# A change to a kernel

A Trainium2 kernel in raw Bass. Each change is traced through the code before it is run; then its result is given, and at the end why.

## The inputs

From the reference program:

~~~python
kernel_name = 'mk_hybrid_d1_jaxref_r8_4f3e2b'
~~~

The reference program's inputs, by name, type and shape:

~~~text
L0_attn_a_x: float32 [2, 1024, 128]
L0_attn_a_Wq1: float32 [128, 128]
L0_attn_a_Wq2: float32 [128, 128]
L0_attn_a_Wk1: float32 [128, 128]
L0_attn_a_Wk2: float32 [128, 128]
L0_attn_a_Wv: float32 [128, 256]
L0_attn_a_Wc: float32 [256, 128]
L0_attn_a_lq1: float32 [16, 8]
L0_attn_a_lk1: float32 [16, 8]
L0_attn_a_lq2: float32 [16, 8]
L0_attn_a_lk2: float32 [16, 8]
L0_attn_b_Wq: float32 [128, 1024]
L0_attn_b_Wk: float32 [128, 1024]
L0_attn_b_Wv: float32 [128, 1024]
L0_attn_b_Wo: float32 [1024, 128]
L0_attn_b_Wa: float32 [128, 16]
L0_attn_b_ba: float32 [16]
L0_ffn_router_w: float32 [8, 128]
L0_ffn_w_gate: float32 [8, 128, 512]
L0_ffn_w_up: float32 [8, 128, 512]
L0_ffn_w_down: float32 [8, 512, 128]
~~~

## The kernel

This version passes the check below. Parts that the changes do not touch are left out, as marked.

~~~python
import math
from contextlib import ExitStack
import concourse.bass as bass
from concourse import mybir
F32 = mybir.dt.float32
BF16 = mybir.dt.bfloat16
U32 = mybir.dt.uint32
ALU = mybir.AluOpType
ACT = mybir.ActivationFunctionType
AX = mybir.AxisListType
P = 128
LAMBDA_INIT = 0.8 - 0.6 * math.exp(-0.3 * (2 - 1))
# ... lines 13 to 18 left out
    def __init__(self, eng, sem, base=0):
        self.eng, self.sem, self.n, self.base = eng, sem, 0, base
    def link(self, ins):
        self.n += 1
        ins.then_inc(self.sem, 1)
        self.eng.wait_ge(self.sem, self.base + self.n)
def from_(t, lo):
    return not isinstance(t, int) or t >= lo
# ... lines 27 to 29 left out
def layer_norm(nc, tag, X, XN, XNT, ident, NT, x_loaded=None, on_pool=None, on_pe=None, on_sync=None,
               tp=None, on_dve=None):
    with ExitStack() as ctx:
# ... lines 33 to 45 left out
        block = ctx.enter_context(nc.Block())
        if on_pool is not None:
            @block.gpsimd
            def _(pool):
                on_pool()
        if on_sync is not None:
            @block.sync
            def _(sp):
                on_sync(sp)
        @block.vector
        def _(dve):
            chain = Chain(dve, dve_step)
            if on_dve is not None:
                on_dve()
            for t in range(NT):
                if x_loaded is not None and t % 4 == 0:
                    dve.wait_ge(x_loaded[t // 4], 16)
                last = nc.vector.bn_stats(stats[:, t, :], X[:, t, :])
            chain.link(last)
            for t in range(NT):
                last = nc.vector.bn_aggr(mv[:, t, :], stats[:, t, :])
            chain.link(last)
            nc.vector.tensor_scalar_add(ve[:], mv[:, :, 1], LN_EPS).then_inc(var_ready, 1)
            dve.wait_ge(sd_ready, 1)
            chain.link(nc.vector.reciprocal(rstd[:], sd[:]))
            for t in range(NT):
                nc.vector.tensor_scalar(XN[:, t, :], X[:, t, :], mv[:, t, 0:1], rstd[:, t:t + 1],
                                        ALU.subtract, ALU.mult).then_inc(xn_ready, 1)
        @block.scalar
        def _(act):
            act.wait_ge(var_ready, 1)
            nc.scalar.activation(sd[:], ve[:], ACT.Sqrt).then_inc(sd_ready, 1)
            for q in range(NT // 4):
                act.wait_ge(tp_ready, q + 1)
                nc.scalar.activation(XNT[:, q * 512:(q + 1) * 512], tp[:, q % 2, :], ACT.Copy).then_inc(tp_free, 1)
        @block.tensor
        def _(pe):
            for t in range(NT):
                q = t // 4
                if t % 4 == 0 and q >= 2:
                    pe.wait_ge(tp_free, q - 1)
                pe.wait_ge(xn_ready, t + 1)
                last = nc.tensor.transpose(tp[:, q % 2, (t % 4) * P:(t % 4 + 1) * P], XN[:, t, :], ident[:])
                if t % 4 == 3:
                    last.then_inc(tp_ready, 1)
                if on_pe is not None and t % 4 == 3 and q:
                    pe.wait_ge(tp_free, q)
                    for j in range(4 * q - 4, 4 * q):
                        on_pe(j)
            if on_pe is not None:
                pe.wait_ge(tp_free, NT // 4)
                for j in range(NT - 4, NT):
                    on_pe(j)
def diff_attention(nc, X, W3, ident, identb, io, scratch, load_next):
    NB, NTOK, D, H, HS = 2, 1024, 128, 16, 8
    NT = NB * NTOK // P
    KB = NTOK // P
    G = NB * H // 2
    U = 4
    VW = 32
# ... lines 106 to 111 left out
    with ExitStack() as ctx:
        def sb(name, shape, dt=F32):
            return ctx.enter_context(nc.sbuf_tensor(name, shape, dt))
        def sem(name):
            return nc.alloc_semaphore(name)
# ... lines 117 to 138 left out
        with ExitStack() as c2:
            XNT = c2.enter_context(nc.sbuf_tensor("a_XNT", [P, NT * P], F32))
# ... lines 141 to 143 left out
            WV = c2.enter_context(nc.sbuf_tensor("a_WV", [P, 2 * P], F32))
            LQ = c2.enter_context(nc.sbuf_tensor("a_LQ", [P, 4, H, HS], F32))
# ... lines 146 to 156 left out
            with ExitStack() as c3:
                XN = c3.enter_context(nc.sbuf_tensor("a_XN", [P, NT, D], F32))
                vpad = nc.alloc_semaphore("a_vpad")
                rows_set = nc.alloc_semaphore("a_rows_set")
# ... lines 161 to 170 left out
                def fill_rows():
                    nc.gpsimd.memset(maskb[:], 0.0).then_inc(mask_zero, 1)
                    nc.gpsimd.wait_ge(mask_zero, 1)
                    nc.gpsimd.affine_select(out=maskb[:], in_=maskb[:], compare_op=ALU.is_ge, fill=NEG, base=0,
                                            pattern=[[0, 4], [-1, P]], channel_multiplier=1).then_inc(rows_set, 1)
# ... lines 176 to 189 left out
            with nc.Block() as block:
                @block.tensor
                def _(pe):
                    pe.wait_ge(w_loaded, 16 * 9)
                    pe.wait_ge(w_turned, 1)
                    for n, (att, qk, b, c) in enumerate(items):
                        if n >= 3:
                            pe.wait_ge(rest_ready, n - 2)
                        nc.tensor.matmul(pp[:, n % 3, :], WP[:, 2 * att + qk, :],
                                         XNT[:, b * NTOK + c * 512:b * NTOK + c * 512 + 512],
                                         start=True, stop=True).then_inc(qk_ready, 1)
                        t = n
                        if t >= 2:
                            pe.wait_ge(v_free, t - 1)
                        nc.tensor.matmul(pv[:, t % 2, 0:2 * P], XNT[:, t * P:(t + 1) * P], WV[:],
                                         start=True, stop=True).then_inc(v_ready, 1)
                @block.scalar
                def _(act):
                    act.wait_ge(lsum_ready, 1)
                    nc.scalar.activation(le[:], ls[:], ACT.Exp).then_inc(lexp_ready, 1)
                    for n in range(len(items) + 1):
                        if n < len(items):
                            act.wait_ge(qk_ready, n + 1)
                            nc.scalar.activation(part_of(n, 0), pp[:, n % 3, :], ACT.Copy).then_inc(p0_ready, 1)
                        if n:
                            act.wait_ge(rest_ready, n)
                            nc.scalar.activation(part_of(n - 1, 1), rest[:, (n - 1) % 3, :], ACT.Copy)\
                              .then_inc(p1_ready, 1)
# ... lines 218 to 244 left out
                def _(pool):
                    for n in range(len(items)):
                        pool.wait_ge(p1_ready, n + 1)
                        nc.gpsimd.tensor_tensor(part_of(n, 2), rest[:, n % 3, :], part_of(n, 1),
                                                ALU.subtract).then_inc(p2_ready, 1)
                @block.sync
                def _(sp):
                    sp.wait_ge(rows_set, 1)
                    for dst, src in ((identx, identb), (maskx, maskb)):
                        for base in HALF:
                            sp.dma_start(dst[64 - base:128 - base], src[base:base + 64]).then_inc(turned_over, 16)
                    for n, (att, qk, b, c) in enumerate(items):
                        if c == 0:
                            continue
                        sp.wait_ge(p2_ready, n + 1)
                        for part in range(3):
                            dst = QK[qk, part, :, b * 8:(b + 1) * 8, :, att, :]
                            sp.dma_start(dst.rearrange("d g h n -> d (g h) n"), parts[:, n // 2, part])\
                              .then_inc(parts_stored[b], 16)
                        if n == len(items) // 2 + 3:
                            sp.wait_ge(parts_stored[0], NSTORED)
                            load_operands(sp, 0, 0)
        with ExitStack() as c2:
# ... lines 268 to 279 left out
            s2_done, exp_done, mask_done, pv_done, pv_free = map(
# ... lines 281 to 324 left out
            with nc.Block() as block:
                @block.sync
                def _(sp):
                    sp.wait_ge(const_s, 1)
                    def m_store(g):
                        sp.wait_ge(s1_free, slot_of["turn", g, 0] + 1)
                        for a, base in enumerate(HALF):
                            for t in range(2):
                                sp.dma_start(QS[base + KR + t:base + KR + t + 1, g % NQ]
                                             .rearrange("o h (k q) -> o (h k) q", q=P),
                                             mrow[2 * KB * a:2 * KB * (a + 1), t]).then_inc(m_rows, 16)
                    load_operands(sp, 1, 1)
                    load_operands(sp, 2, 2)
                    sp.wait_ge(parts_stored[1], NSTORED)
                    m_store(0)
                    for g in range(1, G):
                        m_store(g)
                        if g + 2 < G:
                            sp.wait_ge(s2_done, g * N2 * U)
                            load_operands(sp, g + 2, (g + 2) % NQ)
                @block.tensor
                def _(pe):
                    def max_slot(n):
                        kind, g, i = slots[n]
# ... lines 349 to 351 left out
                        if kind == "turn":
                            pe.wait_ge(m_part, g + 1)
                            nc.tensor.transpose(S1[0:U * KB, b, 0, 0:P], mxc[:], ident[:]).then_inc(s1_done, 1)
# ... lines 355 to 383 left out
                    def score_pair(g, i, h):
                        s, pieces = g % NQ, t2[i]
                        for a, base in enumerate(HALF):
                            j = (g * N2 + i) * U + 2 * h + a
                            if j >= 3:
                                pe.wait_ge(exp_done, j - 2)
# ... lines 390 to 394 left out
                    def value_step(g, n, part):
# ... lines 396 to 409 left out
                        if part == 0:
# ... lines 411 to 415 left out
                            pe.wait_ge(exp_done, (g * N2 + step + 1) * U)
# ... lines 417 to 448 left out
                def _(act):
                    for b in range(NB):
                        act.wait_ge(parts_stored[b], NSTORED)
                    def sums_out(g, c):
                        act.wait_ge(pv_done, g * N2 + (N2 if c else END0 + 1))
                        nc.scalar.activation(OT[:, g, c * 512:(c + 1) * 512], PV[:], ACT.Copy).then_inc(pv_free, 1)
                    for n in range(G * N2):
                        g, i = divmod(n, N2)
                        for u in range(U):
# ... lines 458 to 461 left out
                            nc.scalar.activation(PB[:, j % NPB, :], S2[:, j % 3, :], ACT.Exp, scale=SC).then_inc(exp_done, 1)
# ... lines 463 to 468 left out
                def _(pool):
                    for g in range(G):
                        for i, k in masked:
                            n = g * N2 + i
                            pool.wait_ge(exp_done, (n + 1) * U)
                            first, col = n * U % NPB, t2[i][k][3]
                            tri = PB[:, first:first + U, col:col + P]
                            nc.gpsimd.affine_select(out=tri, in_=tri, compare_op=ALU.is_ge, fill=0.0, base=0,
                                                    pattern=[[0, U], [1, P]], channel_multiplier=-1).then_inc(mask_done, 1)
# ... lines 478 to 522 left out
        with ExitStack() as c2:
            def sb2(name, shape, dt=F32):
                return c2.enter_context(nc.sbuf_tensor(name, shape, dt))
# ... lines 526 to 534 left out
            TP = c2.enter_context(nc.psum_tensor("TP", [P, 16, 2, 2, 32], F32))
# ... lines 536 to 543 left out
            with nc.Block() as block:
                @block.sync
                def _(sp):
                    sp.dma_start(WC[:], io["Wc"].rearrange("(k p) n -> p k n", p=P)).then_inc(wc_loaded, 16)
                    load_next(sp)
# ... lines 549 to 582 left out
                def _(act):
                    for k in range(NP + 4):
                        _, p1, p2, _, p4, _ = stages(k)
                        if p2 is not None:
                            act.wait_ge(var_ready, p2 + 1)
                            nc.scalar.activation(sd[:, p2 % NB2], var[:, p2 % NB2], ACT.Sqrt).then_inc(sd_ready, 1)
                        if p4 is not None:
                            act.wait_ge(yt_done, p4 + 1)
                            nc.scalar.activation(ynT[:], YT[:], ACT.Copy).then_inc(ynt_ready, 1)
                        if p1 is not None:
                            act.wait_ge(yc_ready, p1 + 1)
                            nc.scalar.activation(sq[:, p1 % NB2], yc[:, p1 % NB2], ACT.Square).then_inc(sq_ready, 1)
                @block.gpsimd
                def _(pool):
                    def over_values(ap):
                        return ap.unsqueeze(3).to_broadcast([P, 16, 2, 16])
                    for k in range(NP + 3):
# ... lines 600 to 612 left out
                        if p0 is not None:
                            b = p0 % NB2
                            pool.wait_ge(tp_free, 2 * p0 + 2)
                            nc.gpsimd.tensor_tensor(y1[:, b], y1[:, b], y2[:, b], ALU.subtract).then_inc(y_ready, 1)
# ... lines 617 to 657 left out
class Router:
    E, TOPK, FF = 8, 2, 512
    NT = 16
    SLOTS = NT * TOPK + E - 1
def load_experts(nc, sp, W3, RW, io, loaded):
    E, FF = Router.E, Router.FF
# ... lines 664 to 671 left out
def moe(nc, tag, X, W3, RW, ident, io, scratch, experts_loaded, prefetch, store=None):
    E, FF, NT, SLOTS = Router.E, Router.FF, Router.NT, Router.SLOTS
    FK = FF // P
    NTOK, ROWS = NT * P, 2 * NT * P
# ... lines 676 to 681 left out
    with ExitStack() as ctx:
        def sb(name, shape, dt=F32):
            return ctx.enter_context(nc.sbuf_tensor(f"{tag}_{name}", shape, dt))
        def ps(name, shape):
            return ctx.enter_context(nc.psum_tensor(f"{tag}_{name}", shape, F32))
# ... lines 687 to 690 left out
        XN, XNT = sb("XN", [P, NT, P]), sb("XNT", [P, NT * P])
# ... lines 692 to 701 left out
        tiles, ends, base = (sb(k, [P, E]) for k in ("tiles", "ends", "base"))
# ... lines 703 to 713 left out
        XT, YP, LB = (ps(k, [P, 512]) for k in ("XT", "YP", "LB"))
# ... lines 715 to 736 left out
        with nc.Block() as block:
            @block.sync
            def _(sp):
                for q in range(NQ):
                    sp.wait_ge(xn_ready, TQ * q + TQ)
                    sp.dma_start(XD[q * TQ * P:(q + 1) * TQ * P, :].rearrange("(t p) d -> p t d", p=P), XN[:, quarter(q), :])\
                      .then_inc(xn_stored, 16)
                prefetch(sp)
                results_in(sp, 0)
                if store is not None:
                    for q in range(NQ):
                        sp.wait_ge(summed, q + 1)
                        store(sp, q)
            @block.gpsimd
            def _(pool):
# ... lines 752 to 763 left out
                nc.gpsimd.affine_select(out=tri[:], in_=tri[:], compare_op=ALU.is_gt, fill=0.0, base=0,
                                        pattern=[[1, P]], channel_multiplier=-1).then_inc(const_r, 1)
# ... lines 766 to 789 left out
            def _(pe):
# ... lines 791 to 834 left out
                def x_turn(s):
# ... lines 836 to 838 left out
                    nc.tensor.transpose(XT[:, 0:P], xs[:, s % XB], ident[:]).then_inc(xt_done, 1)
# ... lines 840 to 868 left out
            def _(act):
# ... lines 870 to 872 left out
                def turned_copy(q):
                    act.wait_ge(tp_done, q + 1)
                    nc.scalar.activation(XNT[:, q * 512:(q + 1) * 512], GP[:, q % 2, :], ACT.Copy).then_inc(tp_copied, 1)
# ... lines 876 to 884 left out
                nc.scalar.activation(far_exp[:], far[:], ACT.Exp).then_inc(far_exp_ready, 1)
                def x_copy(s):
                    act.wait_ge(xt_done, s + 1)
                    nc.scalar.activation(xt[:, s % 2], XT[:, 0:P], ACT.Copy).then_inc(xt_copied, 1)
# ... lines 889 to 917 left out
            def _(dve):
# ... lines 919 to 927 left out
                def normalise(q):
                    dve.wait_ge(sd_ready, q + 1)
                    chain.link(nc.vector.reciprocal(rstd[:, quarter(q)], sd[:, quarter(q)]))
                    for t in range(TQ * q, TQ * q + TQ):
                        nc.vector.tensor_scalar(XN[:, t, :], X[:, t, :], mv[:, t, 0:1], rstd[:, t:t + 1],
                                                ALU.subtract, ALU.mult).then_inc(xn_ready, 1)
# ... lines 934 to 960 left out
                nc.vector.tensor_tensor(far[:], top[:, :, 1], top[:, :, 0], ALU.subtract).then_inc(far_ready, 1)
# ... lines 962 to 984 left out
                nc.vector.tensor_scalar(marks[:, :, 1], marks[:, :, 2], iop[:, 0:1], None, ALU.mult).then_inc(marked, 1)
# ... lines 986 to 992 left out
                nc.vector.tensor_scalar(source[:], token[:], float(P), 0.0, ALU.subtract, ALU.max).then_inc(sourced, 1)
# ... lines 994 to 1009 left out
                def gate(s):
                    dve.wait_ge(silu_done, s + 1)
                    dve.wait_ge(u_done, s + 1)
                    nc.vector.tensor_tensor(hs[:, s % 2], gs[:, s % 2], UP[:, s % 2], ALU.mult).then_inc(h_ready, 1)
# ... lines 1014 to 1023 left out
                for q in range(NQ):
                    dve.wait_ge(gathered[q][0], 16)
                    for t in range(TQ * q, TQ * q + TQ):
                        last = nc.vector.scalar_tensor_tensor(out=X[:, t, :], in0=GB[:, q, 0, t % TQ],
                                                              scalar=wts[:, 0, t:t + 1], in1=X[:, t, :], op0=ALU.mult,
                                                              op1=ALU.add)
                    last.then_inc(first_added, 1)
                    dve.wait_ge(weighted, TQ * q + TQ)
# ... lines 1032 to 1038 stand in the diff
    EPS, SHIFT = 1e-6, 2.0
    with ExitStack() as ctx:
        def sb(name, shape, dt=F32):
            return ctx.enter_context(nc.sbuf_tensor("d_" + name, shape, dt))
        def sem(name):
            return nc.alloc_semaphore("d_" + name)
        XNT = sb("XNT", [P, NT * P])
# ... lines 1046 to 1117 stand in the diff
            ins = nc.tensor.matmul(ZP[:, t * H:(t + 1) * H], XNT[:, t * P:(t + 1) * P], WA[:], start=True, stop=True)
            if t == NT - 1:
                ins.then_inc(z_done, 1)
# ... lines 1121 to 1126 stand in the diff
                    nc.tensor.matmul(PA[:, bank, :], xc[:, b], W[:, c * 512:(c + 1) * 512], start=True, stop=True)\
                      .then_inc(proj_done, 1)
                def keys(n, b):
                    pe.wait_ge(xc_ready, n + 1)
                    for c in range(2):
                        if from_(n, 1):
                            pe.wait_ge(elu_done, n * 4 + (c - 1))
                        project_natural(b, c, WK, c)
                def values(n, b, c):
                    pe.wait_ge(elu_done, n * 4 + (c + 1))
                    project_natural(b, c, WV, c)
# ... lines 1138 to 1144 left out
                def keys_turn(n, b, c):
                    if c:
                        pe.wait_ge(kt_copied, n * 2 + 1)
                    else:
# ... lines 1149 to 1151 left out
                        elif n == 1:
                            pe.wait_ge(kt_copied, 2)
# ... lines 1154 to 1157 left out
                def outputs_turn(t, c):
                    if c:
                        pe.wait_ge(yt_copied, t * 2 + 1)
                    else:
                        pe.wait_ge(yn_done, t + 1)
                        pe.wait_ge(kt_copied, t * 2 + 4 if not isinstance(t, int) or t < NT - 1 else 2 * NT)
                    for j in range(4):
                        hp = 4 * c + j
                        last = nc.tensor.transpose(TR[:, j], YN[:, hp * P:(hp + 1) * P], ident[:])
                    last.then_inc(yt_done, 1)
                def project_out(t, half_updates):
                    pe.wait_ge(yt_copied, t * 2 + 2)
                    pe.wait_ge(supd_done, half_updates)
# ... lines 1171 to 1194 stand in the diff
                        pe.wait_ge(comb_done, t * 4 + i)
                    if from_(t, 1) and i % 2 == 0:
                        pe.wait_ge(supd_done, t * 2 + (i // 2 - 1))
                    for j in range(2):
                        hp = 2 * i + j
                        last = nc.tensor.matmul(OX[:, 2 * j * VW:2 * (j + 1) * VW], QT[:, b, hp, :],
                                                S[:, hp].rearrange("p h v -> p (h v)"), start=True, stop=True)
                    last.then_inc(inter_done, 1)
                def within_chunk(t, b, i):
# ... lines 1204 to 1210 stand in the diff
                    if c == 0:
                        pe.wait_ge(ks_done, t + 1)
                        if from_(t, 1):
                            pe.wait_ge(supd_done, t * 2)
                    elif from_(t, 1):
# ... lines 1216 to 1218 left out
                    for j in range(4):
                        for h in range(2):
                            hh = 2 * (4 * c + j) + h
                            last = nc.tensor.matmul(SU[64 * h:64 * h + 64, j * VW:(j + 1) * VW],
                                                    KS[:, b, hh * DH:(hh + 1) * DH], V1[:, b, hh, :],
# ... lines 1224 to 1233 stand in the diff
                        scores(t, b, i + 1)
                    elif not last:
                        scores(t + 1, 1 - b, 0)
# ... lines 1237 to 1258 left out
                        project_out(t - 1, t * 2 + 1)
                keys(0, 0)
                pe.wait_ge(la_ready, 1)
# ... lines 1262 to 1283 stand in the diff
                over_pairs(pe, 2, NT - 1, step)
                step(NT - 1, (NT - 1) % 2, last=True)
                for c in range(2):
# ... lines 1287 to 1289 left out
            @block.scalar
            def _(act):
                def exp_(n, k, j):
# ... lines 1293 to 1301 stand in the diff
                        act.wait_ge(intra_done, (n - 1) * 4)
                        act.wait_ge(su_done, (n - 1) * 2)
                    nc.scalar.activation(V1[:, b, 8 * c:8 * c + 8, 0:DH], PA[:, c].rearrange("p (h v) -> p h v", v=DH),
                                         ACT.Copy).then_inc(v_done, 1)
                def kt_copy(n, b, c):
# ... lines 1307 to 1330 stand in the diff
                    n, nb = t + 1, 1 - b
                    exp_decay(t, b, 1)
                    if not last:
# ... lines 1334 to 1348 left out
                nc.scalar.activation(ez[:], mz[:], ACT.Exp).then_inc(ez_ready, 1)
                act.wait_ge(ez1_ready, 1)
                nc.scalar.activation(lz[:], ez[:], ACT.Ln).then_inc(lz_ready, 1)
# ... lines 1352 to 1355 left out
                act.wait_ge(l_ready, 1)
                nc.scalar.activation(eL[:], L[:], ACT.Exp).then_inc(e_ready, 1)
                act.wait_ge(rem_ready, 1)
                nc.scalar.activation(wk[:], rem[:], ACT.Exp).then_inc(e_ready, 1)
                tp = TP[:, 0:NT * H].rearrange("p (t k h) -> p t k h", t=NT, h=2)
                for h in range(2):
                    q = slice(64 * h, 64 * h + 64)
                    nc.scalar.activation(dec[q], tp[q, :, :, h], ACT.Exp).then_inc(e_ready, 1)
# ... lines 1364 to 1374 stand in the diff
                over_pairs(act, 2, NT - 1, step)
                step(NT - 1, (NT - 1) % 2, last=True)
                yt_copy(NT - 1, 0)
                yt_copy(NT - 1, 1)
            @block.gpsimd
            def _(pool):
# ... lines 1381 to 1394 stand in the diff
                    if from_(t, 2):
                        pool.wait_ge(su_done, (t - 1) * 2)
                    nc.gpsimd.tensor_tensor(KS[:, b].rearrange("p (h v) -> p h v", v=DH),
                                            Kn[:, b].rearrange("p (h v) -> p h v", v=DH),
                                            wk[:, bass.ds(t, 1), :].rearrange("p o h -> p (o h)").unsqueeze(2)
                                            .to_broadcast([P, H, DH]), ALU.mult).then_inc(ks_done, 1)
                def state_decayed(t, c):
                    if from_(t, 1):
                        pool.wait_ge(supd_done, t * 2 + (c - 1))
                    q = slice(4 * c, 4 * c + 4)
                    nc.gpsimd.tensor_tensor(SD[:, q].rearrange("p k h v -> p k (h v)"),
                                            S[:, q].rearrange("p k h v -> p k (h v)"),
                                            dec[:, bass.ds(t, 1), q].rearrange("p o h -> p (o h)").unsqueeze(2)
                                            .to_broadcast([P, 4, 2 * VW]), ALU.mult).then_inc(sd_done, 1)
                def divide(t, b):
# ... lines 1410 to 1412 left out
                    nc.gpsimd.tensor_tensor(YN[:].rearrange("p (h v) -> p h v", v=DH), O[:, b, :, 0:DH],
                                            rd[:].unsqueeze(2).to_broadcast([P, H, DH]), ALU.mult).then_inc(yn_done, 1)
                def step(t, b, last=False, copy=True):
# ... lines 1416 to 1426 left out
                    if copy:
                        x_copy(t + 2, b)
                    if not last:
# ... lines 1430 to 1438 stand in the diff
                mask(0, 0)
                step(0, 0)
                step(1, 1)
# ... lines 1442 to 1445 left out
            @block.vector
            def _(dve):
                def elu(n, k, j, dst):
                    dve.wait_ge(exp_done, n * 4 + (k + 1))
                    nc.vector.scalar_tensor_tensor(out=dst, in0=PA[:, j % 2], scalar=0.0, in1=etmp[:, k], op0=ALU.max,
                                                   op1=ALU.add).then_inc(elu_done, 1)
                def elu_keys(n, b):
                    if from_(n, 2):
# ... lines 1454 to 1457 left out
                def elu_queries(n, b):
                    if from_(n, 2):
                        dve.wait_ge(inter_done, (n - 1) * 4)
                    for c in range(2):
                        elu(n, 2 + c, 4 + c, QT[:, b, 4 * c:4 * c + 4].rearrange("p k q -> p (k q)"))
                def weigh(t, i):
                    dve.wait_ge(masked, t * 4 + (i + 1))
# ... lines 1465 to 1471 stand in the diff
                        dve.wait_ge(yn_done, t - 1)
                    nc.vector.tensor_tensor(ox[:], OX[:, 0:4 * VW].rearrange("p (h v) -> p h v", v=VW),
                                            eL[:, bass.ds(t, 1), 4 * i:4 * i + 4].rearrange("p o h -> p (o h)")
                                            .unsqueeze(2).to_broadcast([P, 4, VW]), ALU.mult).then_inc(ox_ready, 1)
                    dve.wait_ge(ox_ready, t * 4 + (i + 1))
                    nc.vector.tensor_tensor(O[:, b, 4 * i:4 * i + 4].rearrange("p h v -> p (h v)"), OI[:, 0:4 * VW],
                                            ox[:].rearrange("p h v -> p (h v)"), ALU.add).then_inc(comb_done, 1)
                def reciprocals(t, b):
                    dve.wait_ge(comb_done, t * 4 + 4)
                    if from_(t, 1):
                        dve.wait_ge(yn_done, t)
                    nc.vector.tensor_scalar_add(rd[:], O[:, b, :, DH], EPS).then_inc(rd_step, 1)
                    dve.wait_ge(rd_step, t + 1)
                    nc.vector.reciprocal(rd[:], rd[:]).then_inc(rd_ready, 1)
                def update(t, c):
                    dve.wait_ge(su_done, t * 2 + (c + 1))
                    dve.wait_ge(sd_done, t * 2 + (c + 1))
                    dve.wait_ge(inter_done, t * 4 + (2 * c + 2))
# ... lines 1490 to 1495 left out
                def add_out(t):
                    dve.wait_ge(wo_done, t + 1)
                    xs = X[:, bass.ds(t, 1), :].rearrange("p o d -> p (o d)")
                    nc.vector.tensor_tensor(xs, xs, SU[:, 0:D], ALU.add).then_inc(x_added, 1)
# ... lines 1500 to 1522 left out
                zp = ZP[:, 0:NT * H].rearrange("p (t h) -> p t h", h=H)
                chain.link(nc.vector.tensor_tensor(zz[:], zp, ba[:].unsqueeze(1).to_broadcast([P, NT, H]), ALU.add))
                chain.link(nc.vector.tensor_scalar_add(zz[:], zz[:], SHIFT))
                nc.vector.scalar_tensor_tensor(out=mz[:], in0=zz[:], scalar=-1.0, in1=zz[:], op0=ALU.mult,
                                               op1=ALU.min).then_inc(mz_ready, 1)
                dve.wait_ge(ez_ready, 1)
                nc.vector.tensor_scalar_add(ez[:], ez[:], 1.0).then_inc(ez1_ready, 1)
                dve.wait_ge(lz_ready, 1)
                nc.vector.scalar_tensor_tensor(out=la[:], in0=zz[:], scalar=0.0, in1=lz[:], op0=ALU.min,
# ... lines 1532 to 1546 stand in the diff
                    nc.vector.memset(dec[:, t, :], 0.0).then_inc(cut_ready, 1)
                dve.wait_ge(cut_ready, 4)
# ... lines 1549 to 1555 left out
def program(nc, io, out, upto="all"):
    NT = 16
    with ExitStack() as ctx:
        X = ctx.enter_context(nc.sbuf_tensor("X", [P, NT, P], F32))
        W3 = ctx.enter_context(nc.sbuf_tensor("W3", [P, 3 * Router.E * Router.FF], F32))
        RW = ctx.enter_context(nc.sbuf_tensor("RW", [P, Router.E], F32))
        experts_loaded = ctx.enter_context(nc.semaphore("experts_loaded"))
        ident = ctx.enter_context(nc.sbuf_tensor("ident", [P, P], F32))
# ... lines 1564 to 1570 stand in the diff
            @block.gpsimd
            def _(pool):
                nc.gpsimd.memset(ident[:], 0.0).then_inc(ident_zero, 1)
                nc.gpsimd.memset(identb[:], 0.0).then_inc(ident_zero, 1)
                pool.wait_ge(ident_zero, 2)
                for m in (ident, identb):
                    nc.gpsimd.affine_select(out=m[:], in_=m[:], compare_op=ALU.not_equal, fill=1.0, base=0,
                                            pattern=[[-1, P]], channel_multiplier=1).then_inc(ident_zero, 1)
# ... lines 1579 to 1584 left out
        HDH = 16 * 64
        between = ctx.enter_context(ExitStack())
        WQ, WK, WV = (between.enter_context(nc.sbuf_tensor("d_" + n, [P, HDH], F32)) for n in ("WQ", "WK", "WV"))
        WO = between.enter_context(nc.sbuf_tensor("d_WO", [P, HDH // P, P], F32))
        WA, ba = (between.enter_context(nc.sbuf_tensor("d_" + n, [P, 16], F32)) for n in ("WA", "ba"))
        d_loaded = ctx.enter_context(nc.semaphore("d_loaded"))
        def load_decay_weights(sp):
            for w, n in ((WA, "Wa"), (WK, "Wk"), (WV, "Wv"), (WQ, "Wq")):
                sp.dma_start(w[:], d[n]).then_inc(d_loaded, 16)
            sp.dma_start(ba[:], d["ba"].partition_broadcast(P)).then_inc(d_loaded, 16)
            sp.dma_start(WO[:], d["Wo"].rearrange("(k p) d -> p k d", p=P)).then_inc(d_loaded, 16)
        if upto != "attn_a":
            with nc.cleanup_on_exit():
# ... lines 1598 to 1604 stand in the diff
              .then_inc(out_stored, 16)
        if upto == "all":
            with nc.cleanup_on_exit():
                moe(nc, "m2", X, W3, RW, ident, f, scratch, experts_loaded, lambda sp: None, store_out)
        with nc.Block() as block:
            @block.sync
            def _(sp):
                sp.wait_ge(out_stored, 16 * 4)
# ... lines 1613 to 1630 left out
~~~

## The check

Each version is built for the chip and then run in the instruction-level simulator with its race detector on. The run must end, and the outputs must be finite and agree with the reference within bounds. A version can fail by a data race, a semaphore race, a deadlock, NaN or inf, wrong values, a read of memory that it has not written, or a refusal by the build. The simulator fills memory that was never written with NaN and refuses most reads of bytes that still belong to an earlier tile. The race detector takes semaphore waits and drains, with what follows from them, as order. Queue order serves between TensorE's matmuls and transposes, except in the row-tile case below; on another engine it does not order a compute instruction's write after an earlier compute instruction's read, whatever the distance. It also counts as data races, when nothing orders them, two engines on one PSUM bank and 32-partition quadrant, reads included; two matmuls from different row tiles of one tiling mode into one bank and quadrant; and two Pool instructions in which different Q7 cores both read or both write the same 16 partitions, the cores being counted from each operand's start partition. A wait on an engine's compute instruction covers its earlier compute instructions. Most reads of SBUF or PSUM bytes last written under another tensor's name are refused, padding included.

## Change 1, to the kernel above

~~~diff
--- before.py
+++ after.py
@@ -1032,7 +1032,7 @@
                     dve.wait_ge(first_added, q + 1)
                     nc.vector.tensor_tensor(X[:, quarter(q), :], X[:, quarter(q), :], GB[:, q, 1], ALU.add)\
                       .then_inc(summed, 1)
-def decay_attention(nc, X, ident, identb, weights):
+def decay_attention(nc, X, ident, weights, LR):
     NT, CPS, D, H, DH = 16, 8, 128, 16, 64
     HP, HG = H // 2, 4
     VW = DH + 1
@@ -1046,72 +1046,57 @@
         WQ, WK, WV, WO, WA, ba, wb_loaded = weights
         triu = sb("triu", [P, P])
         gate_d = sb("gate", [P, 4])
-        LT = sb("LT", [P, NT, P], BF16)
-        pick = sb("pick", [P, H, P], BF16)
-        pick1 = sb("pick1", [P, H])
+        LTS = sb("LTS", [P, 2, P])
+        LQ = sb("LQ", [P, 2, H, P])
         ones = sb("ones", [P, P])
-        la, L, nL, eL, wk, rem = (sb(n, [P, NT, H]) for n in ("la", "L", "nL", "eL", "wk", "rem"))
+        la, L, nL, eL, wk = (sb(n, [P, NT, H]) for n in ("la", "L", "nL", "eL", "wk"))
         dec = sb("dec", [P, NT, HP])
         S = sb("S", [P, HP, 2, VW])
         V1 = sb("V1", [P, 2, H, VW])
-        zz, mz, ez, lz = (sb(n, [P, NT, H]) for n in ("zz", "mz", "ez", "lz"))
-        Lp = sb("Lp", [P, NT, 3, H], BF16)
-        Lr = sb("Lr", [P, NT, H])
         xc = sb("xc", [P, 2, P])
-        nlc = sb("nlc", [P, 2, H])
         etmp = sb("etmp", [P, 4, 512])
-        enegs = sb("enegs", [P, 4, 512])
+        enegs = sb("enegs", [P, 2, 512])
         Kn = sb("Kn", [P, 2, H * DH])
         QT = sb("QT", [P, 2, HP, P])
-        KTZ = sb("KTZ", [P, 2, HP, 2, P])
+        KT = sb("KT", [P, 2, HP, P])
         KS = sb("KS", [P, 2, H * DH])
         SD = sb("SD", [P, HP, 2, VW])
-        DM = sb("DM", [P, 2, 4, P])
-        WB = sb("WB", [P, 2, 4, P])
+        DM = sb("DM", [P, 4, 2, 2, P])
+        WB = sb("WB", [P, 2, 2, 2, P])
         ox = sb("ox", [P, 4, VW])
         O = sb("O", [P, 2, H, VW])
+        zz, mz, ez, lz, rem = (O[:].rearrange("p b h v -> p (b h v)")[:, m * NT * H:(m + 1) * NT * H]
+                               .rearrange("p (t h) -> p t h", h=H) for m in range(5))
         rd = sb("rd", [P, H])
         YN = sb("YN", [P, H * DH])
         YTS = sb("YTS", [P, HP, P])
         def psum(name, shape):
             return ctx.enter_context(nc.psum_tensor("d_" + name, shape, F32))
-        PA, AT, LB = psum("PA", [P, 2, 512]), psum("AT", [P, 4, P]), psum("LB", [P, 4, P])
+        PA, AT = psum("PA", [P, 2, 512]), psum("AT", [P, 2, 512])
         OI, OX = psum("OI", [P, 512]), psum("OX", [P, 512])
         TR, SU = psum("TR", [P, 4, P]), psum("SU", [P, 512])
         names = ("xc_ready", "proj_done", "elu_done", "v_done", "exp_done", "yt_done", "yt_copied", "kt_done",
-                 "kt_copied", "lb_done", "at_done", "expd_done", "neg_done", "w_done", "inter_done", "intra_done",
+                 "kt_copied", "at_done", "expd_done", "neg_done", "w_done", "inter_done", "intra_done",
                  "ox_ready", "comb_done", "rd_step", "rd_ready", "yn_done", "wo_done", "x_added", "su_done", "ks_done",
                  "sd_done", "supd_done", "masked")
         (xc_ready, proj_done, elu_done, v_done, exp_done, yt_done, yt_copied, kt_done,
-         kt_copied, lb_done, at_done, expd_done, neg_done, w_done, inter_done, intra_done,
+         kt_copied, at_done, expd_done, neg_done, w_done, inter_done, intra_done,
          ox_ready, comb_done, rd_step, rd_ready, yn_done, wo_done, x_added, su_done, ks_done,
          sd_done, supd_done, masked) = map(sem, names)
-        ZP, LP, TP = LB[:].rearrange("p h n -> p (h n)"), OI, OX
-        LTP = (AT[0:3 * H].rearrange("p h n -> p (h n)"), SU[0:3 * H, :])
+        ZP, LP, TP, LTP = AT[:, 0], OI, OX, SU
+        lq_loaded = [sem(f"lq_loaded{b}") for b in range(2)]
         (const_d, z_done, step_d, mz_ready, ez_ready, ez1_ready, lz_ready, la_ready, l_done, rem_ready, l_ready, e_ready,
-         lp_ready, lt_done, lt_copied, nl_ready, nlc_ready, cut_ready) = map(
+         lt_done, lt_copied, lt_stored, nl_ready, cut_ready) = map(
             sem, ("const", "z_done", "step", "mz_ready", "ez_ready", "ez1_ready", "lz_ready", "la_ready", "l_done",
-                  "rem_ready", "l_ready", "e_ready", "lp_ready", "lt_done", "lt_copied", "nl_ready", "nlc_ready",
-                  "cut_ready"))
+                  "rem_ready", "l_ready", "e_ready", "lt_done", "lt_copied", "lt_stored", "nl_ready", "cut_ready"))
         def constants():
             nc.gpsimd.memset(ones[:], 1.0).then_inc(const_d, 1)
             nc.gpsimd.memset(triu[:], 1.0).then_inc(const_d, 1)
-            nc.gpsimd.memset(pick1[:], 0.0).then_inc(const_d, 1)
-            nc.gpsimd.wait_ge(const_d, 3)
+            nc.gpsimd.wait_ge(const_d, 2)
             nc.gpsimd.affine_select(out=triu[:], in_=triu[:], compare_op=ALU.is_ge, fill=0.0, base=0,
                                     pattern=[[1, P]], channel_multiplier=-1).then_inc(const_d, 1)
-            for part in range(3):
-                if part:
-                    nc.gpsimd.wait_ge(const_d, 4 + part)
-                nc.gpsimd.affine_select(out=pick1[:], in_=pick1[:], compare_op=ALU.not_equal, fill=1.0,
-                                        base=-H * part, pattern=[[-1, H]],
-                                        channel_multiplier=1).then_inc(const_d, 1)
-            nc.gpsimd.wait_ge(const_d, 7)
-            nc.gpsimd.tensor_copy(pick[:], pick1[:].unsqueeze(2).to_broadcast([P, H, P])).then_inc(const_d, 1)
-            nc.gpsimd.memset(LT[:].bitcast(U32), 0).then_inc(const_d, 1)
+            nc.gpsimd.memset(V1[:, :, :, DH:VW], 1.0).then_inc(const_d, 1)
             nc.gpsimd.memset(S[:], 0.0).then_inc(const_d, 1)
-            nc.gpsimd.memset(V1[:], 1.0).then_inc(const_d, 1)
-            nc.gpsimd.memset(KTZ[:], 0.0).then_inc(const_d, 1)
         def decay_logits(t):
             if t == 0:
                 nc.tensor.wait_ge(wb_loaded, 16 * 6)
@@ -1121,6 +1106,16 @@
         XN = etmp[:].rearrange("p k (t d) -> p (k t) d", d=P)
         layer_norm(nc, "d_ln", X, XN, XNT, ident, NT, None, constants, decay_logits, None, PA)
         with nc.Block() as block:
+            @block.sync
+            def _(sp):
+                sp.wait_ge(lt_copied, 1)
+                sp.dma_start(LR.rearrange("(g t) h n -> (t h) g n", g=2), LTS[:]).then_inc(lt_stored, 16)
+                sp.wait_ge(lt_stored, 16)
+                for t in range(NT):
+                    if t >= 2:
+                        sp.wait_ge(expd_done, (t - 1) * 4)
+                    sp.dma_start(LQ[:, t % 2].rearrange("p h n -> p (h n)"),
+                                 LR[t].rearrange("h n -> (h n)").partition_broadcast(P)).then_inc(lq_loaded[t % 2], 16)
             @block.tensor
             def _(pe):
                 def project_natural(b, bank, W, c):
@@ -1171,24 +1166,17 @@
                     for hp in range(HP):
                         last = nc.tensor.matmul(SU[:, 0:D], YTS[:, hp], WO[:, hp], start=(hp == 0), stop=(hp == HP - 1))
                     last.then_inc(wo_done, 1)
-                def decays(t, b, i):
-                    if i or from_(t, 1):
-                        pe.wait_ge(expd_done, t * 4 + i)
-                    for j in range(4):
-                        last = nc.tensor.matmul(LB[:, j], pick[:, 4 * i + j],
-                                                LT[:, bass.ds(t, 1), :].rearrange("p o n -> p (o n)"),
-                                                start=True, stop=True)
-                    last.then_inc(lb_done, 1)
                 def scores(t, b, i):
                     if i or from_(t, 1):
                         pe.wait_ge(w_done, t * 4 + i)
                     if i % 2 == 0:
                         pe.wait_ge(kt_copied, t * 2 + (1 + i // 2))
                         pe.wait_ge(elu_done, t * 4 + (3 + i // 2))
-                    for j in range(4):
-                        h = 4 * i + j
-                        last = nc.tensor.matmul(AT[:, j], KTZ[:, b, h // 2, h % 2, :], QT[:, b, h // 2, :],
-                                                start=True, stop=True)
+                    for r in range(2):
+                        for a in range(2):
+                            q = slice(64 * a, 64 * a + 64)
+                            last = nc.tensor.matmul(AT[:, a, r * P:(r + 1) * P], KT[q, b, 2 * i + r], QT[q, b, 2 * i + r],
+                                                    start=True, stop=True)
                     last.then_inc(at_done, 1)
                 def across_chunks(t, b, i):
                     if i or from_(t, 1):
@@ -1204,7 +1192,7 @@
                     pe.wait_ge(w_done, t * 4 + (i + 1))
                     for j in range(4):
                         h = 4 * i + j
-                        last = nc.tensor.matmul(OI[:, j * VW:(j + 1) * VW], WB[:, i % 2, j, :], V1[:, b, h, :],
+                        last = nc.tensor.matmul(OI[:, j * VW:(j + 1) * VW], WB[:, i % 2, j % 2, j // 2], V1[:, b, h, :],
                                                 start=True, stop=True)
                     last.then_inc(intra_done, 1)
                 def state(t, b, c):
@@ -1224,10 +1212,6 @@
                                                     start=True, stop=True)
                     last.then_inc(su_done, 1)
                 def slot(t, b, i, last=False):
-                    if i < 3:
-                        decays(t, b, i + 1)
-                    elif not last:
-                        decays(t + 1, 1 - b, 0)
                     across_chunks(t, b, i)
                     within_chunk(t, b, i)
                     if i < 3:
@@ -1262,22 +1246,16 @@
                 laf = la[:].rearrange("p t h -> p (t h)")
                 nc.tensor.matmul(LP[:, 0:NT * H], triu[:], laf, start=True, stop=True)
                 nc.tensor.matmul(TP[:, 0:NT * H], ones[:], laf, start=True, stop=True).then_inc(l_done, 1)
+                pe.wait_ge(l_ready, 1)
+                for g in range(2):
+                    last = nc.tensor.transpose(LTP[:, g * P:(g + 1) * P],
+                                               L[:, 8 * g:8 * g + 8].rearrange("p t h -> p (t h)"), ident[:])
+                last.then_inc(lt_done, 1)
                 for c in range(2):
                     values(0, 0, c)
                 for c in range(2):
                     keys_turn(0, 0, c)
                     queries(0, 0, c)
-                pe.wait_ge(lp_ready, 1)
-                for q in range(NT // 4):
-                    if q >= 2:
-                        pe.wait_ge(lt_copied, q - 1)
-                    for j in range(4):
-                        last = nc.tensor.matmul(LTP[q % 2][:, j * P:(j + 1) * P],
-                                                Lp[:, 4 * q + j].rearrange("p a h -> p (a h)"), identb[:],
-                                                start=True, stop=True)
-                    last.then_inc(lt_done, 1)
-                pe.wait_ge(lt_copied, NT // 4)
-                decays(0, 0, 0)
                 scores(0, 0, 0)
                 step(0, 0)
                 step(1, 1)
@@ -1293,9 +1271,11 @@
                     act.wait_ge(proj_done, n * 6 + (j + 1))
                     if from_(n, 1):
                         act.wait_ge(elu_done, n * 4 + (k - 3))
-                    nc.scalar.activation(enegs[:, k], PA[:, j % 2], ACT.Relu, scale=-1.0).then_inc(neg_done, 1)
+                    if n * 4 + k >= 2:
+                        act.wait_ge(exp_done, n * 4 + k - 1)
+                    nc.scalar.activation(enegs[:, k % 2], PA[:, j % 2], ACT.Relu, scale=-1.0).then_inc(neg_done, 1)
                     act.wait_ge(neg_done, n * 4 + (k + 1))
-                    nc.scalar.activation(etmp[:, k], enegs[:, k], ACT.Exp, scale=-1.0).then_inc(exp_done, 1)
+                    nc.scalar.activation(etmp[:, k], enegs[:, k % 2], ACT.Exp, scale=-1.0).then_inc(exp_done, 1)
                 def v_copy(n, b, c):
                     act.wait_ge(proj_done, n * 6 + (3 + c))
                     if from_(n, 2):
@@ -1307,24 +1287,20 @@
                     act.wait_ge(kt_done, n * 2 + (c + 1))
                     if from_(n, 2):
                         act.wait_ge(at_done, (n - 1) * 4)
-                    for h in range(2):
-                        q = slice(64 * h, 64 * h + 64)
-                        last = nc.scalar.activation(KTZ[q, b, 4 * c:4 * c + 4, h, :], TR[q], ACT.Copy)
-                    last.then_inc(kt_copied, 1)
+                    nc.scalar.activation(KT[:, b, 4 * c:4 * c + 4], TR[:], ACT.Copy).then_inc(kt_copied, 1)
                 def yt_copy(t, c):
                     act.wait_ge(yt_done, t * 2 + (c + 1))
                     if from_(t, 1):
                         act.wait_ge(wo_done, t)
                     nc.scalar.activation(YTS[:, 4 * c:4 * c + 4], TR[:], ACT.Copy).then_inc(yt_copied, 1)
                 def exp_decay(t, b, i):
-                    act.wait_ge(lb_done, t * 4 + (i + 1))
                     if i == 0:
-                        act.wait_ge(xc_ready, t + 1)
-                    if i >= 2 or from_(t, 1):
-                        act.wait_ge(w_done, t * 4 + (i - 1))
+                        act.wait_ge(lq_loaded[b], 16 * (t // 2 + 1))
+                    if from_(t, 1):
+                        act.wait_ge(w_done, (t - 1) * 4 + (i + 1))
                     for j in range(4):
                         h = 4 * i + j
-                        last = nc.scalar.activation(DM[:, i % 2, j], LB[:, j], ACT.Exp, bias=nlc[:, b, h:h + 1])
+                        last = nc.scalar.activation(DM[:, i, j % 2, j // 2], LQ[:, b, h], ACT.Exp, bias=nL[:, t, h:h + 1])
                     last.then_inc(expd_done, 1)
                 def step(t, b, last=False):
                     first = isinstance(t, int) and t == 0
@@ -1364,11 +1340,7 @@
                 for c in range(2):
                     kt_copy(0, 0, c)
                     exp_(0, 2 + c, 4 + c)
-                for q in range(NT // 4):
-                    act.wait_ge(lt_done, q + 1)
-                    nc.scalar.activation(LT[0:3 * H, 4 * q:4 * q + 4].rearrange("p t n -> p (t n)"), LTP[q % 2], ACT.Copy)\
-                      .then_inc(lt_copied, 1)
-                act.wait_ge(nlc_ready, 2)
+                act.wait_ge(nl_ready, 1)
                 exp_decay(0, 0, 0)
                 step(0, 0)
                 step(1, 1)
@@ -1381,14 +1353,13 @@
                 def x_copy(n, b):
                     if from_(n, 2):
                         pool.wait_ge(proj_done, (n - 1) * 6)
-                        pool.wait_ge(expd_done, (n - 1) * 4)
-                    nc.gpsimd.tensor_copy(xc[:, b], XNT[:, bass.ds(n * P, P)])
-                    nc.gpsimd.tensor_copy(nlc[:, b], nL[:, bass.ds(n, 1), :].rearrange("p o h -> p (o h)"))\
-                      .then_inc(xc_ready, 1)
+                    nc.gpsimd.tensor_copy(xc[:, b], XNT[:, bass.ds(n * P, P)]).then_inc(xc_ready, 1)
                 def mask(t, i):
                     pool.wait_ge(expd_done, t * 4 + (i + 1))
                     nc.gpsimd.tensor_tensor(gate_d[:, i:i + 1], ident[:, 0:1], ident[:, 0:1], ALU.add)
-                    nc.gpsimd.affine_select(out=DM[:, i % 2], in_=DM[:, i % 2], compare_op=ALU.is_ge, fill=0.0, base=0,
+                    nc.gpsimd.affine_select(out=DM[:, i].rearrange("p a r n -> p (a r) n"),
+                                            in_=DM[:, i].rearrange("p a r n -> p (a r) n"),
+                                            compare_op=ALU.is_ge, fill=0.0, base=0,
                                             pattern=[[0, 4], [1, P]], channel_multiplier=-1).then_inc(masked, 1)
                 def keys_decayed(t, b):
                     pool.wait_ge(elu_done, t * 4 + 2)
@@ -1430,9 +1401,6 @@
                         mask(t + 1, 0)
                 for n in range(2):
                     nc.gpsimd.tensor_copy(xc[:, n], XNT[:, n * P:(n + 1) * P]).then_inc(xc_ready, 1)
-                pool.wait_ge(nl_ready, 1)
-                for n in range(2):
-                    nc.gpsimd.tensor_copy(nlc[:, n], nL[:, n, :]).then_inc(nlc_ready, 1)
                 pool.wait_ge(cut_ready, 4)
                 state_decayed(0, 0)
                 keys_decayed(0, 0)
@@ -1465,7 +1433,8 @@
                     dve.wait_ge(at_done, t * 4 + (i + 1))
                     if i >= 2 or from_(t, 1):
                         dve.wait_ge(intra_done, t * 4 + (i - 1))
-                    nc.vector.tensor_tensor(WB[:, i % 2], AT[:], DM[:, i % 2], ALU.mult).then_inc(w_done, 1)
+                    nc.vector.tensor_tensor(WB[:, i % 2].rearrange("p a r n -> p a (r n)"), AT[:, :, 0:2 * P],
+                                            DM[:, i].rearrange("p a r n -> p a (r n)"), ALU.mult).then_inc(w_done, 1)
                 def combine(t, b, i):
                     dve.wait_ge(intra_done, t * 4 + (i + 1))
                     if i == 0 and from_(t, 2):
@@ -1532,15 +1501,13 @@
                                                op1=ALU.subtract).then_inc(la_ready, 1)
                 dve.wait_ge(l_done, 1)
                 nc.vector.tensor_copy(L[:].rearrange("p t h -> p (t h)"), LP[:, 0:NT * H]).then_inc(l_ready, 1)
+                dve.wait_ge(lt_done, 1)
+                nc.vector.tensor_copy(LTS[:].rearrange("p g n -> p (g n)"), LTP[:, 0:2 * P]).then_inc(lt_copied, 1)
                 dve.wait_ge(l_ready, 1)
                 nc.vector.tensor_tensor(rem[:].rearrange("p t h -> p (t h)"), TP[:, 0:NT * H],
                                         L[:].rearrange("p t h -> p (t h)"), ALU.subtract).then_inc(rem_ready, 1)
                 nc.vector.tensor_scalar_mul(nL[:], L[:], -1.0).then_inc(nl_ready, 1)
                 elu_keys(0, 0)
-                chain.link(nc.vector.tensor_copy(Lp[:, :, 0], L[:]))
-                chain.link(nc.vector.tensor_tensor(Lr[:], L[:], Lp[:, :, 0], ALU.subtract))
-                chain.link(nc.vector.tensor_copy(Lp[:, :, 1], Lr[:]))
-                nc.vector.tensor_tensor(Lp[:, :, 2], Lr[:], Lp[:, :, 1], ALU.subtract).then_inc(lp_ready, 1)
                 dve.wait_ge(e_ready, 4)
                 for t in range(0, NT, CPS):
                     nc.vector.memset(eL[:, t, :], 0.0).then_inc(cut_ready, 1)
@@ -1564,7 +1531,8 @@
         identb = ctx.enter_context(nc.sbuf_tensor("identb", [P, P], BF16))
         ident_zero = ctx.enter_context(nc.semaphore("ident_zero"))
         out_stored = ctx.enter_context(nc.semaphore("out_stored"))
-        scratch = {"qk": nc.dram_tensor("qk_parts", [2, 3, 8, 16, 2, 2, 1024], BF16, kind="Internal"),
+        scratch = {"lr": nc.dram_tensor("l_rows", [NT, 16, P], F32, kind="Internal"),
+                   "qk": nc.dram_tensor("qk_parts", [2, 3, 8, 16, 2, 2, 1024], BF16, kind="Internal"),
                    "xn": nc.dram_tensor("xn_rows", [NT * P, P], F32, kind="Internal"),
                    "yd": nc.dram_tensor("yd_rows", [2 * NT * P + Router.SLOTS * P, P], F32, kind="Internal")}
         with nc.Block() as block:
@@ -1598,7 +1566,7 @@
                 moe(nc, "m1", X, W3, RW, ident, f, scratch, experts_loaded, load_decay_weights)
         if upto not in ("attn_a", "ffn1"):
             with nc.cleanup_on_exit():
-                decay_attention(nc, X, ident, identb, (WQ, WK, WV, WO, WA, ba, d_loaded))
+                decay_attention(nc, X, ident, (WQ, WK, WV, WO, WA, ba, d_loaded), scratch["lr"])
         between.close()
         def store_out(sp, q):
             sp.dma_start(out.rearrange("b (t p) d -> p (b t) d", p=P)[:, 4 * q:4 * q + 4, :], X[:, 4 * q:4 * q + 4, :])\
~~~

### Trace

1. Hunks in order.
- Signature: `identb` is dropped and `LR` added.
- Buffers: `LT`, `pick`, `pick1`, `Lp`, `Lr`, `nlc`, `KTZ` go. `LTS`, `LQ`, `KT` come. `enegs` shrinks to 2 and `DM` grows to one slot per i. `zz..rem` become views of `O`.
- PSUM: `AT` takes two banks, `LB` goes, `ZP=AT[:,0]`, `LTP=SU`.
- `constants()` goes from 12 to 5 increments.
- A new sync block stores `LTS` to `LR` and loads `LQ` per t.
- PE: `decays` is removed, `scores` uses K=64 row tiles, `within_chunk` is re-indexed, and two transposes of `L` are added.
- ACT: `enegs[:, k % 2]`, one `kt_copy` activation, and `exp_decay` from `LQ` and `nL`.
- Pool: the `nlc` copies are removed and the mask covers `DM[:, i]`.
- DVE: `weigh` is reshaped, the `LTS` copy is added, the `Lp` chain is removed.
- Program: scratch `lr` `[16,16,128]` and the call.

2. Space. Added: `LTS` 1024, `LQ` 16384, `DM` +4096, together 21504 B. Removed: `LT` 4096, `pick` 4096, `pick1` 64, `rem` 1024, `zz..lz` 4096, `Lp` 1536, `Lr` 1024, `nlc` 128, `enegs` 4096, `KTZ` to `KT` 8192, together 28352 B. SBUF use falls. PSUM is 2+2+1+1+1+1 = 8 banks, all of them, as before.

3. Do the views in `O` clash? `O` has 2·16·65 = 2080 elements; five views of 256 end at 1280. They are disjoint and keep the tensor's name. `combine(0)` overwrites 0..1039, including part of `rem`. ACT reads `rem` into `wk` with `e_ready`, and DVE does `dve.wait_ge(e_ready, 4)` (1+1+2) before any combine. DVE's own reads of `zz` and `lz` come before `la_ready`, which PE waits for before `l_done`, which DVE waits for. All are ordered.

4. Constants. The `triu` select waits `const_d` 2, which the two memsets alone can give, since the later increments follow that wait. `V1[:, :, :, DH:VW]` is set to 1 and `v_copy` writes `0:DH`, so every byte is written. No printed line elsewhere waits on `const_d`; the left-out lines cannot be checked for one.

5. The L rows. PE waits `l_ready` and transposes `L[:, 8g:8g+8]` `[128,128]` into `SU[:, 0:256]`; fp32 in, fp32 out, legal. Does DVE block PE? DVE issues the `L` copy, then waits `lt_done`; PE needs only `l_ready`, so no cycle. DVE copies to `LTS`, increments `lt_copied`, and goes on to `elu_keys(0, 0)`. PE's later `values` waits `elu_done` 1, a later DVE instruction, so the first `SU` write by `state` follows the DVE read.

6. DRAM trip. `"(g t) h n -> (t h) g n"` gives t stride 2048 and h stride 128, which merge to 128 rows of stride 128. Partition 16t+h of `LTS[:, g]` is head h of chunk 8g+t, the transpose's order. The load follows `sp.wait_ge(lt_stored, 16)`; the Trainium skill's DMA page says only the full increment shows the data landed, and 16 is that. The DRAM bytes are therefore written before being read.

7. `LQ` slots. At t=0 and 1 there is no wait. At t=2, `expd_done` ≥ 4, the end of `exp_decay(0,·)`. At t=15, ≥ 56 = 13·4+4, the end of chunk 13, the slot's earlier user. ACT waits `lq_loaded[b]` at 16·(t//2+1): 16 for t=0 and 1, 32 for t=2, 128 for t=15. Each slot has its own semaphore, and load t+2 starts only after ACT passed wait t, so no two loads mix increments. SP depends on ACT two chunks back, so no cycle.

8. Could t be a register value, making `n * 4 + k >= 2` or `nL[:, t, ...]` ill-formed? `over_pairs` is left out and `from_` admits non-integers. The range is 2 to 15, thirteen steps, and the calls around it use integers. The printed lines show no register loop, so no failure can be drawn from this; some doubt remains.

9. `DM` slots. `exp_decay(t,i)` for t≥1 waits `w_done` ≥ (t-1)·4+i+1, which is `weigh(t-1,i)`, itself after `masked`. At t=1, i=0 the value is 1; at t=15, i=3 it is 60. Both earlier users are done. The bias `nL` is ready by `act.wait_ge(nl_ready, 1)` and never rewritten in print.

10. Heads. j = 2r+a; `DM[:, i, j % 2, j // 2]` is [a, r]. `scores` multiplies `KT[q, b, 2 * i + r]` by `QT[q, ...]` for half a into `AT[:, a, r*P]`, head 4i+2r+a. `WB[:, i % 2, j % 2, j // 2]` agrees. `weigh` pairs `[P,2,256]` with `[P,2,256]`, one PSUM input. The affine select sees 4×128 with pattern `[[0, 4], [1, P]]`, indifferent to head order.

11. Row tiles. a=0 uses partitions 0–63 and a=1 uses 64–127, both operands alike. Do two row tiles meet in one bank? `AT` is `[P, 2, 512]` fp32, so `AT[:, a]` is one 2 KiB bank; each row tile keeps its own bank for every i and t. `start=True` clears bits only in that bank, and the two r outputs occupy different columns without accumulation. `at_done` on the last matmul covers the earlier ones; the TensorE page of the Trainium skill has matmuls finishing in program order. The next `scores` waits `w_done`, so DVE has left both banks.

12. Rewrites of the operands. `kt_copy(n)` waits `at_done` ≥ (n-1)·4, the last scores of n-2. `elu_queries(n)` waits `inter_done` (n-1)·4; in `slot`, `scores(t, b, i + 1)` with i=2 precedes `across_chunks(t,b,3)`, so it is covered.

13. `enegs`. For m = 4n+k, the Relu waits `exp_done` ≥ m-1, the Exp of m-2 in the same slot (parity of m is parity of k). m=2 waits 1, m=4 waits 3. ACT had already issued that Exp, so it cannot stall.

14. Waits lost. PE no longer waits on `lt_copied` or `expd_done`. Does its first `OX` write still follow ACT's `dec` reads of `TP`? `scores(0,0,0)` waits `kt_copied` 1, and ACT's `kt_copy` is issued after `dec`, so it is covered. DVE's reads of `TP`, `LP` and `ZP` precede `elu_keys`, covered by `elu_done`. `x_copy` keeps `proj_done`, the only reader of `xc`. ACT's lost `xc_ready` wait served `nlc`, now gone. `chain` counts its own links, so the four removed ones leave it consistent.

15. Weighing. No fault was found. The riskiest new access is the reloading of `LQ[:, t % 2]` over bytes ACT reads, closed by `sp.wait_ge(expd_done, (t - 1) * 4)`; next are the K=64 row tiles, closed by the per-half banks of `AT`. Remaining doubt lies in unseen lines: `over_pairs`, and any leftover use of a removed name or count. The forecast is a pass.

Verdict before the run: it passes the check (chance of passing: 84 in 100).

### Result

The version passed the check. It also gave the right result on a Trainium2 chip.

## Why change 1 passed

A near version deadlocked:

~~~text
DeadlockException: Deadlock detected!
simulate(): machine quiescent with 68 timeline(s) still parked — deadlock:
  core 0 I-12774: parked on SemWait { wait: SyncWait { sync_type: semaphore, id: 146, ant_name: Some("d_lt_copied"), wait_mode: sem_ge_imm, wait_value: Some(1), wait_reg: None }, receive_overhead_ns: 0 }
  core 0 I-12815: parked on SemWait { wait: SyncWait { sync_type: semaphore, id: 106, ant_name: Some("d_elu_done"), wait_mode: sem_ge_imm, wait_value: Some(1), wait_reg: None }, receive_overhead_ns: 29 }
[cut]
~~~

From that version to this one:

~~~diff
--- before.py
+++ after.py
@@ -1247,4 +1247,9 @@
                 nc.tensor.matmul(LP[:, 0:NT * H], triu[:], laf, start=True, stop=True)
                 nc.tensor.matmul(TP[:, 0:NT * H], ones[:], laf, start=True, stop=True).then_inc(l_done, 1)
+                pe.wait_ge(l_ready, 1)
+                for g in range(2):
+                    last = nc.tensor.transpose(LTP[:, g * P:(g + 1) * P],
+                                               L[:, 8 * g:8 * g + 8].rearrange("p t h -> p (t h)"), ident[:])
+                last.then_inc(lt_done, 1)
                 for c in range(2):
                     values(0, 0, c)
@@ -1252,9 +1257,4 @@
                     keys_turn(0, 0, c)
                     queries(0, 0, c)
-                pe.wait_ge(l_ready, 1)
-                for g in range(2):
-                    last = nc.tensor.transpose(LTP[:, g * P:(g + 1) * P],
-                                               L[:, 8 * g:8 * g + 8].rearrange("p t h -> p (t h)"), ident[:])
-                last.then_inc(lt_done, 1)
                 scores(0, 0, 0)
                 step(0, 0)
~~~

The easiest place to break was the new handshake over `L`. DVE issues the copy that gives `l_ready`, then stops at `dve.wait_ge(lt_done, 1)`. Its `elu_keys(0, 0)` comes after that wait.

PE's `values(0, 0, 0)` waits `elu_done` for 0·4+0+1 = 1, which only that later DVE work can raise. PE must therefore signal `lt_done` before it enters `values`. In this version it does: `pe.wait_ge(l_ready, 1)`, the two transposes and `last.then_inc(lt_done, 1)` stand before the `values` loop, and they need only `l_ready`.

The near version had the same lines after `queries(0, 0, c)`. PE then waited for `elu_done` while DVE waited for `lt_done`. The message shows `d_elu_done` parked at 1, likely PE's wait in `values(0, 0, 0)`, and `d_lt_copied` parked at 1, likely the sync engine's `sp.wait_ge(lt_copied, 1)`, starved because DVE makes that copy after its wait. DVE's own wait is not among the lines printed.

The rule comes from the code: each engine takes its queue in order, so two waits that each stand ahead of the other's signal form a cycle.

The trace in hindsight. Step 5 decided it: it asked whether DVE blocks PE, and closed it with "PE needs only `l_ready`, so no cycle", noting that `values` needs a later DVE instruction. That is the pair the near version reversed.

One count is false, in step 14: "the four removed ones leave it consistent". The change removes three `chain.link` calls; the fourth removed instruction ended in `.then_inc(lp_ready, 1)` and was no link. The conclusion stands, since `Chain` counts its own links.

Step 8 rested on the left-out `over_pairs`, and step 4 noted left-out lines that might wait on `const_d`. The passing run settles both as harmless here, as well as the doubt over leftover names.

To carry over. When a change adds a handshake between two in-order engines, list for each engine what it must get past before it sends the signal, and check that none of those waits needs something the other engine issues only after receiving that signal.
